# A change to a kernel

A Trainium2 kernel in raw Bass. Each change is traced through the code before it is run; then its result is given, and at the end why.

## The inputs

From the reference program:

~~~python
kernel_name = 'mk_seq_postln_d2_jaxref_r8_9ca7a5'
~~~

The reference program's inputs, by name, type and shape:

~~~text
L0_attn_x: float32 [8, 512, 128]
L0_attn_w_qkv: float32 [384, 128]
L0_attn_w_out: float32 [128, 128]
L0_attn_gamma: float32 [128]
L0_attn_beta: float32 [128]
L0_ffn_keys: float32 [16, 128]
L0_ffn_w1: float32 [16, 512, 128]
L0_ffn_b1: float32 [16, 512]
L0_ffn_w2: float32 [16, 128, 512]
L0_ffn_b2: float32 [16, 128]
L0_ffn_rw: float32 [16, 128]
L0_ffn_rb: float32 [16]
L1_attn_W_write: float32 [128, 128]
L1_attn_W_read: float32 [128, 128]
L1_attn_decay: float32 []
L1_attn_log_alpha: float32 []
L1_ffn_Wr: float32 [128, 8]
L1_ffn_Wg: float32 [8, 128, 512]
L1_ffn_Wu: float32 [8, 128, 512]
L1_ffn_Wd: float32 [8, 512, 128]
~~~

## The kernel

This version passes the check below. Parts that the changes do not touch are left out, as marked.

~~~python
from contextlib import ExitStack
import concourse.bass as bass
from concourse import mybir
F32 = mybir.dt.float32
BF16 = mybir.dt.bfloat16
U32 = mybir.dt.uint32
I32 = mybir.dt.int32
ALU = mybir.AluOpType
ACT = mybir.ActivationFunctionType
AX = mybir.AxisListType.X
P = 128
D = 128
B, L = 8, 512
T = L // P
NT = B * T
# ... lines 16 to 18 left out
WIN = [0, 96, 192, 288, 384]
QLO = [0, 112, 208, 304, 400, 512]
NW = len(WIN)
NQ = [QLO[w + 1] - QLO[w] for w in range(NW)]
# ... lines 23 to 25 left out
TILE = 256
S2 = TILE // P
HID = 512
NC_H = HID // P
CH = 512
E0, K0 = 16, 4
E1, K1 = 8, 2
# ... lines 33 to 48 stand in the diff
C_EVEN = C_CAUSAL + L
# ... lines 50 to 55 left out
PAIRS = max_tiles(E0, K0) // 2
class Chain:
    def __init__(self, eng, sem, base=0):
        self.eng, self.sem, self.base, self.n = eng, sem, base, 0
    def link(self, ins):
        ins.then_inc(self.sem, 1)
        self.n += 1
        self.eng.wait_ge(self.sem, self.base + self.n)
        return ins
# ... lines 65 to 70 left out
def bc(ap, axis, n):
    ap = ap.unsqueeze(axis)
    shape = list(ap.shape)
    shape[axis] = n
    return ap.to_broadcast(shape)
def program(nc, x_in, w_all, wq_s, wk_s, wv_t, wo_t, gamma, beta, keys_t, rw_t, rb, b1, b2,
            w_write, w_read_t, decay, log_alpha, wr, const, const_b, out):
    ctx = ExitStack()
    with ctx:
        scope = ctx
        def sb(name, shape, dt=F32):
            return scope.enter_context(nc.sbuf_tensor(name, shape, dt))
        def pb(name):
            return ctx.enter_context(nc.psum_tensor(name, [P, 512], F32))
        def sem(name):
            return ctx.enter_context(nc.semaphore(name))
        cf = sb("cf", [P, C_COLS])
        cb = sb("cb", [P, CB_COLS], BF16)
        ident = cf[:, C_IDENT:C_IDENT + P]
        neg_low = cf[:, C_NEG:C_NEG + 2]
        iota_e = cf[:, C_IOTA:C_IOTA + E0]
        base_e = cf[:, C_BASE:C_BASE + E0]
# ... lines 93 to 99 left out
        steps = cf[:, C_STEP:C_STEP + E0]
# ... lines 101 to 113 stand in the diff
        ones_f = sb("ones_f", [P, P])
# ... lines 115 to 121 left out
        dexp = sb("dexp", [P, 1])
# ... lines 123 to 133 stand in the diff
        y = sb("y", [P, T, D])
        stat2 = sb("stat2", [P, T, 6])
# ... lines 136 to 142 stand in the diff
        ix8 = sb("ix8", [P, T, 8], U32)
        dtop = sb("dtop", [P, T, K0])
        etop = sb("etop", [P, T, K0])
        ssum = sb("ssum", [P, T])
        rsum = sb("rsum", [P, T])
        idf = sb("idf", [P, T, K0])
# ... lines 149 to 153 left out
        slf = sb("slf", [P, T * K0])
# ... lines 155 to 157 left out
        ntile = sb("ntile", [P, E0])
        ntile_sum = sb("ntile_sum", [P, E0])
# ... lines 160 to 170 stand in the diff
        rstd = sb("rstd", [P, T])
# ... lines 172 to 182 left out
        rden = sb("rden", [P, G, 4])
# ... lines 184 to 192 stand in the diff
        hid = sb("hid", [P, NC_H, TILE])
        h_hi = sb("h_hi", [P, 2, NC_H, TILE], BF16)
        h_lo = sb("h_lo", [P, 2, NC_H, TILE], BF16)
        ysb = sb("ysb", [P, 2, S2, D])
# ... lines 197 to 204 stand in the diff
        stat3 = sb("stat3", [P, T, 6])
        mv3 = sb("mv3", [P, T, 2])
        ve3 = sb("ve3", [P, T])
# ... lines 208 to 217 stand in the diff
        proj = [pb("proj0"), pb("proj1")]
# ... lines 219 to 226 left out
        xt_bank, h_bank, y_bank = xbank, s_bank + t_bank, [avbank, proj[0]]
        v_bank, ws_bank, r_bank = avbank, t_bank, proj[0]
# ... lines 229 to 243 stand in the diff
                "s_ready max_done nm_ready nm_split st_ready exp_done av_ready ao_ready ao_turned "
# ... lines 245 to 260 stand in the diff
        scattered1 = pair_of("scattered1_")
        o_stored = pair_of("o_stored")
        raw_in = [sem("raw_in0"), sem("raw_in1")]
# ... lines 264 to 270 stand in the diff
        def experts_of(eng, n, p, count):
# ... lines 272 to 277 left out
        def over_tiles(eng, n, tile, ch=None, steps=0, use=True):
            more = more_pairs(eng, n)
            last_tile = 2 * more + 1
            def one(j, par, first, last, e_before, e):
# ... lines 282 to 301 left out
        def over_attention(eng, body, ch=None, steps=0):
# ... lines 303 to 316 left out
        def apart(eng):
            eng.nop(nofuse=True)
        block = ctx.enter_context(nc.Block())
        @block.sync
        def _(sp):
            for dst, src in [(xres[:, 0:T, :], x_tiles[:, 0:T, :]), (cf[:, 0:C_NMAT], const[:, 0:C_NMAT]),
# ... lines 323 to 327 left out
                sp.dma_start(dst, src).then_inc(loaded, 16)
            for dst, src in [(xres[:, T:NT, :], x_tiles[:, T:NT, :]), (wo[:, :], wo_t), (b1_sb[:, :], b1),
                             (wr_sb[:, :], wr), (cf[:, C_NMAT:C_COLS], const[:, C_NMAT:C_COLS])]:
# ... lines 331 to 337 stand in the diff
            def fill_tails(n):
                sp.wait_ge(tails_ready[n], 1)
# ... lines 340 to 346 stand in the diff
            def expert_tiles(n):
                def load(j, par):
                    row = sp.value_load(table[0:1, bass.ds(j, 1)], min_val=0, max_val=experts[n] * REGION - TILE)
# ... lines 350 to 355 stand in the diff
                        load(j + 2, par)
                sp.wait_ge(table_kept[n], 1)
# ... lines 358 to 387 stand in the diff
            def rstd_of(b):
                pool.wait_ge(var_ready, b + 1)
                pool.tensor_tensor(rstd[:, :], ve[:, :], nhalf, ALU.pow).then_inc(rstd_ready, 1)
            def low_of(win, w, g):
                pool.wait_ge(exp_done, G * win + g + 1)
                width = 4 * NQ[w]
# ... lines 394 to 405 stand in the diff
                        rstd_of(b + 2)
                    low_of(b * NW + w, w, 3)
                    if prev == 2 and w > 0:
# ... lines 409 to 420 stand in the diff
            def scatter(n, par, t, ks):
                for k in ks:
# ... lines 423 to 488 stand in the diff
            rstd_of_y(B)
            send(0, B - 2, 0)
            send(0, B - 1, 1)
            store_tiles(0)
# ... lines 493 to 507 stand in the diff
            ch = Chain(dve, dve_step)
            dve.wait_ge(loaded, 16 * LOADS)
            dve.wait_ge(init_done, 1)
            dve.tensor_tensor(keys2[:, :], keys_sb[:, 0, :], keys_sb[:, 0, :], ALU.mult).then_inc(keys_ready, 1)
# ... lines 512 to 613 left out
            def place(n, b, par):
                e_n, k_n = experts[n], top[n]
# ... lines 616 to 619 left out
                for k in range(k_n):
                    ins = dve.tensor_tensor(pr[:, :, k, 0:e_n], oh[:, :, k, :], r2[:, :, 0:e_n], ALU.mult)
                ch.link(ins)
# ... lines 623 to 631 stand in the diff
                ch.link(dve.tensor_copy(cnt[:, 0:e_n], xbank[:, 0:e_n]))
                dve.tensor_tensor(tails[0:1, 0:e_n], cnt[0:1, 0:e_n], base_e[0:1, 0:e_n], ALU.add).then_inc(tails_ready[n], 1)
# ... lines 634 to 643 left out
                ch.link(dve.tensor_scalar(tile_e[:, 2:3], tile_e[:, 2:3], float(TILE), None, ALU.mult))
                ch.link(dve.scalar_tensor_tensor(out=tile_e[:, 2:3], in0=tile_e[:, 0:1], scalar=float(REGION),
# ... lines 646 to 654 stand in the diff
                dve.tensor_copy(quads[0:1, :, 2:4], in_pairs[:, 1:PAIRS + 1, :])
                dve.tensor_copy(table[0:1, 0:2 * PAIRS + 2], xbank[0:1, P:P + 2 * PAIRS + 2])
                dve.tensor_copy(table[0:1, 2 * PAIRS + 2:2 * PAIRS + 3], xbank[0:1, 2 * P:2 * P + 1]).then_inc(table_kept[n], 1)
            def expert_tiles(n):
# ... lines 659 to 663 left out
                def split(j, par, half, src):
                    c = slice(2 * half, 2 * half + 2)
                    ch.link(dve.tensor_copy(h_hi[:, par, c, :], src[:, c, :]))
                    dve.tensor_tensor(h_lo[:, par, c, :], src[:, c, :], h_hi[:, par, c, :],
                                      ALU.subtract).then_inc(split_done[n], 1)
# ... lines 669 to 699 left out
# ... lines 700 to 724 stand in the diff
                        ch.link(ins)
                    else:
                        ins.then_inc(comb_done, 1)
                        dve.wait_ge(comb_done, B * n + b + 1)
            def y_stats():
                stats(lambda t: y[:, t, :], stat2, mv2, ve2, var2_ready)
            def norm_apply(count, dst, ready):
                dve.wait_ge(rstd2_ready, count)
                for t in range(T):
                    ins = dve.tensor_scalar(dst(t), y[:, t, :], mv2[:, t, 0:1], rstd2[:, t:t + 1],
                                            ALU.subtract, ALU.mult)
                ins.then_inc(ready, 1)
# ... lines 737 to 741 left out
            def linear_body(b, i, par, nxt, nxt2):
                def more(ks):
                    if nxt:
                        combine(0, b + 1, i + par + 1, 1 - par, ks)
                for e in range(T):
# ... lines 747 to 753 stand in the diff
                    y_stats()
                dve.wait_ge(reads_ready, b + 1)
                dve.scalar_tensor_tensor(out=y3[:, :, :].rearrange("p t d -> p (t d)"),
                                         in0=x2w[:, :, :].rearrange("p t d -> p (t d)"), scalar=2.0,
                                         in1=r_bank[:, :], op0=ALU.mult, op1=ALU.add).then_inc(y3_ready, 1)
                dve.wait_ge(y3_ready, b + 1)
                stats(lambda t: y3[:, t, :], stat3, mv3, ve3, var3_ready)
# ... lines 761 to 769 stand in the diff
# ... lines 770 to 778 left out
            def residual(b):
                dve.wait_ge(o_ready, b + 1)
                dve.scalar_tensor_tensor(out=y[:, :, :].rearrange("p t d -> p (t d)"),
                                         in0=xres[:, bass.ds(b * T, T), :].rearrange("p t d -> p (t d)"), scalar=2.0,
                                         in1=proj[0][:, :], op0=ALU.mult, op1=ALU.add).then_inc(y_ready, 1)
# ... lines 784 to 786 left out
            def normalise(b, i, par, kept=True):
# ... lines 788 to 794 stand in the diff
                    before, after = w > 0 or prev, w < NW - 1 or nxt
# ... lines 796 to 877 left out
# ... lines 878 to 884 stand in the diff
            dve.wait_ge(decay_ready, 1)
            dve.wait_ge(x1_kept, B)
            combine(0, 0, 1, 0, range(K0))
            y_stats()
# ... lines 889 to 895 stand in the diff
        @block.scalar
        def _(act):
# ... lines 898 to 916 left out
            def keep_turned(win, w):
                lo, hi = QLO[w], QLO[w + 1]
                act.wait_ge(ao_turned, win + 1)
                nc.scalar.copy(ao_t[:, lo:hi], ao_ps[:, 0:NQ[w]]).then_inc(ao_copied, 1)
            def probs(win, w, g):
# ... lines 922 to 926 left out
                nc.scalar.activation(prob_hi[:, g, 0:width], t_bank[g % 2][:, 0:width], ACT.Exp,
# ... lines 928 to 939 stand in the diff
# ... lines 940 to 944 left out
                    if w > 0 or prev:
                        keep_turned(win - 1, (w - 1) % NW)
                    if w in (0, 1, 3) and nxt:
# ... lines 948 to 953 stand in the diff
# ... lines 954 to 957 left out
                    if w == 2 and nxt:
                        half(b + 1, 4)
# ... lines 960 to 970 stand in the diff
            def expert_tiles(n):
                def hi_of(j, par):
                    act.wait_ge(g_turned[n], j + 1)
                    nc.scalar.copy(xt_hi[:, par, :], xt_bank[:, 0:TILE]).then_inc(xhi_done[n], 1)
                def tile(j, par, first, last, e_before, e):
                    if not last:
                        hi_of(j + 1, 1 - par)
                    if n == 0:
                        act.wait_ge(split_done[n], 2 * j)
                    else:
                        act.wait_ge(gated, NC_H * j)
                    for c in range(NC_H):
                        if n == 0:
                            if c % 2 == 0:
                                act.wait_ge(h_ready[n], 2 * j + c // 2 + 1)
                            ins = nc.scalar.activation(
                                act_out[:, c, :], h_bank[2 * par + c // 2][:, (c % 2) * TILE:(c % 2 + 1) * TILE],
                                ACT.Gelu, bias=b1_sb[:, bass.ds(e * NC_H + c, 1)])
                            if c % 2 == 1:
                                ins.then_inc(act_done[n], 1)
                        else:
                            act.wait_ge(h_ready[n], NC_H * j + c + 1)
                            nc.scalar.activation(act_out[:, c, :], h_bank[c][:, 0:TILE],
                                                 ACT.Silu).then_inc(act_done[n], 1)
                    if n == 1:
                        for half in range(2):
                            c = slice(2 * half, 2 * half + 2)
                            act.wait_ge(gated, NC_H * j + 2 * half + 2)
                            nc.scalar.copy(h_hi[:, par, c, :], hid[:, c, :]).then_inc(gated_high, 1)
                        if not first:
                            take_out(j - 1, 1 - par)
                def take_out(j, par):
                    act.wait_ge(yp_ready[n], j + 1)
                    act.wait_ge(y_stored[n][par], tile_rounds(j, par))
                    nc.scalar.copy(ysb[:, par, :, :], y_bank[par][:, 0:S2 * D].rearrange("p (s d) -> p s d", s=S2)
                                   ).then_inc(y_done[n], 1)
                act.wait_ge(table_kept[n], 1)
                hi_of(0, 0)
                last_tile, _ = over_tiles(act, n, tile, use=n == 0)
                if n == 1:
                    take_out(last_tile, 1)
            def keep_x2_turned(b):
                act.wait_ge(x2_turned, b + 1)
                nc.scalar.copy(x2_t[:, 1:L + 1], proj[1][:, :]).then_inc(x2_copied, 1)
            def linear_body(b, i, par, nxt, nxt2):
                act.wait_ge(vv_ready, b + 1)
                nc.scalar.copy(vv[:, :, :].rearrange("p t d -> p (t d)"), v_bank[:, :]).then_inc(vv_copied, 1)
                if nxt:
# ... lines 1019 to 1026 stand in the diff
            nc.scalar.activation(dlog[:, :], dexp[:, :], ACT.Ln, bias=1.0).then_inc(dlog_ready, 1)
            act.wait_ge(wc_ready, 1)
            nc.scalar.activation(wc[:, :], avbank[:, 0:D], ACT.Identity, scale=alpha[:, 0:1])
            act.wait_ge(init_done, 1)
# ... lines 1031 to 1033 left out
            values(0, 0)
# ... lines 1035 to 1047 stand in the diff
        @block.tensor
        def _(pe):
            pe.wait_ge(loaded, 16 * LOADS)
            pe.wait_ge(keys_ready, 1)
            pe.wait_ge(init_done, 1)
# ... lines 1053 to 1184 left out
# ... lines 1185 to 1191 stand in the diff
                for t in range(T):
                    ins = pe.matmul(dst[:, t, 0:experts[n]], x1_t[:, t * P:(t + 1) * P], (g_route, wr_sb)[n][:, :],
                                    start=True, stop=True)
                ins.then_inc(lg_ready[n], 1)
            def ranks(n, b, dst):
                e_n = experts[n]
# ... lines 1198 to 1207 left out
            def tile_table(n):
# ... lines 1209 to 1215 left out
                ins.then_inc(table_turned[n], 1)
# ... lines 1217 to 1230 stand in the diff
                def outputs(j, par, e):
                    pe.wait_ge(y_done[n], j)
                    for half in range(2):
                        pe.wait_ge(split_done[n], 2 * j + half + 1)
                        for k in range(S2):
# ... lines 1236 to 1242 stand in the diff
                    ins.then_inc(yp_ready[n], 1)
                def hidden(j, par, e):
                    pe.wait_ge(xlo_done[n], j + 1)
                    for c in range(NC_H):
                        if n == 0:
                            ins = hidden_chunk(h_bank[2 * par + c // 2][:, (c % 2) * TILE:(c % 2 + 1) * TILE], W1_AT, e, c, par)
                            if c % 2 == 1:
                                ins.then_inc(h_ready[n], 1)
                        else:
                            if not (type(j) is int and j == 0):
                                pe.wait_ge(gated, NC_H * j - NC_H + c + 1)
                            hidden_chunk(h_bank[c][:, 0:TILE], WG_AT, e, c, par)
# ... lines 1255 to 1260 stand in the diff
                turn_rows(2, 0)
# ... lines 1262 to 1278 left out
            def linear_body(b, i, par, nxt, nxt2):
                pe.wait_ge(x2_copied, b + 1)
                for e in range(T):
# ... lines 1282 to 1286 left out
                    if e >= 2:
                        pe.wait_ge(decayed, T * b + e - 1)
                    pe.matmul(ws_bank[e % 2][:, 0:L - e * P], x2_t[:, e * P:(e + 1) * P], x2_t[:, 1 + e * P:1 + L],
                              start=True, stop=True).then_inc(ws_ready, 1)
                pe.wait_ge(vv_copied, b + 1)
# ... lines 1292 to 1298 stand in the diff
                    turn_x2(b + 1)
# ... lines 1300 to 1330 left out
    row = np.arange(P)
# ... lines 1332 to 1399 left out
~~~

## The check

Each version is built for the chip and then run in the instruction-level simulator with its race detector on. The run must end, and the outputs must be finite and agree with the reference within bounds. A version can fail by a data race, a semaphore race, a deadlock, NaN or inf, wrong values, a read of memory that it has not written, or a refusal by the build. The simulator fills memory that was never written with NaN and refuses most reads of bytes that still belong to an earlier tile.

## Change 1, to the kernel above

~~~diff
--- before.py
+++ after.py
@@ -33,16 +33,19 @@
 REGION = B * L + TILE
 W_COLS = 2 * E0 * HID + 3 * E1 * HID
 CHUNKS = W_COLS // CH
-CPB = CHUNKS // B
+CHUNKS_0 = 2 * E0 * HID // CH
+CPB_0 = CHUNKS_0 // B
+CPB_1 = (CHUNKS - CHUNKS_0) // B
+XW = D + 1
 W1_AT, W2_AT = 0, E0 * HID
-WG_AT = 2 * E0 * HID
-WU_AT = WG_AT + E1 * HID
-WD_AT = WU_AT + E1 * HID
+WG_AT = 0
+WU_AT = E1 * HID
+WD_AT = 2 * E1 * HID
 SCALE = float(HD) ** -0.5
 DEPTH_SCALE = 12.0 ** -0.5
-DVE_STEPS = 26
+DVE_STEPS = 25
 STACK_BANK = [1, 1, 0, 1, 1, 0, 1, 0]
-DVE_STEPS_1 = 21
+DVE_STEPS_1 = 20
 DVE_STEPS_2 = 4
 C_IDENT, C_NEG, C_IOTA, C_BASE, C_NHALF, C_ROW, C_STEP = 0, 128, 130, 146, 162, 166, 167
 C_NMAT, C_CAUSAL = 183, 183 + L
@@ -101,13 +104,9 @@
         nmat = cf[:, C_NMAT:C_NMAT + L]
         even = cf[:, C_EVEN:C_EVEN + 1]
         causal = cf[:, C_CAUSAL:C_CAUSAL + L]
-        w_hi = sb("w_hi", [P, W_COLS], BF16)
-        w_lo = sb("w_lo", [P, W_COLS], BF16)
+        w0_hi = sb("w0_hi", [P, 2 * E0 * HID], BF16)
+        w0_lo = sb("w0_lo", [P, 2 * E0 * HID], BF16)
         w_raw = sb("w_raw", [P, 2, CH])
-        wqs = sb("wqs", [P, 512])
-        wks = sb("wks", [P, 512])
-        wv = sb("wv", [P, P])
-        wo = sb("wo", [P, P])
         gb = sb("gb", [P, 2])
         keys_sb = sb("keys_sb", [P, 2, E0])
         keys2 = sb("keys2", [P, E0])
@@ -123,11 +122,9 @@
         dlog = sb("dlog", [P, 1])
         alpha = sb("alpha", [P, 1])
         wc = sb("wc", [P, D])
-        zeros = sb("zeros", [P, S2 * D])
+        tail_rows = sb("tail_rows", [P, S2, XW])
+        decay_m = sb("decay_m", [P, L])
         xres = sb("xres", [P, NT, D])
-        sres = [sb("sres0", [P, NT, K0]), sb("sres1", [P, NT, K1])]
-        eres = [sb("eres0", [P, NT, K0]), sb("eres1", [P, NT, K1])]
-        gres = [sb("gres0", [P, NT, K0], U32), sb("gres1", [P, NT, K1], U32)]
         wres = sb("wres", [P, NT, K0])
         carry = [sb("carry0", [P, E0]), sb("carry1", [P, E1])]
         carry_b = [sb("carry0_b", [P, E0], BF16), sb("carry1_b", [P, E1], BF16)]
@@ -136,7 +133,7 @@
         mv2 = sb("mv2", [P, T, 2])
         ve2 = sb("ve2", [P, T])
         rstd2 = sb("rstd2", [P, T])
-        x1w = sb("x1w", [P, 2, T, D])
+        x1p = sb("x1p", [P, 2, T, K0, XW])
         x1_t = y[:, :, :].rearrange("p t d -> p (t d)")
         lg = sb("lg", [P, T, E0])
         mx8 = sb("mx8", [P, T, 8])
@@ -160,11 +157,14 @@
         past = sb("past", [P, E0])
         past_n = sb("past_n", [P, E0])
         tile_e = sb("tile_e", [P, 8])
-        shift = sb("shift", [P, E0])
         table = sb("table", [1, 2 * PAIRS + 3], I32)
         quads = sb("quads", [1, PAIRS, 4], I32)
         tails = sb("tails", [1, E0], I32)
         scope = ExitStack()
+        wqs = sb("wqs", [P, 512])
+        wks = sb("wks", [P, 512])
+        wv = sb("wv", [P, P])
+        wo = sb("wo", [P, P])
         stat = sb("stat", [P, T, 6])
         mv = sb("mv", [P, T, 2])
         ve = sb("ve", [P, T])
@@ -184,9 +184,13 @@
         ao = sb("ao", [P, D])
         ao_t = sb("ao_t", [P, L])
         scope.close()
+        scope = ctx
+        w1_hi = sb("w1_hi", [P, 3 * E1 * HID], BF16)
+        w1_lo = sb("w1_lo", [P, 3 * E1 * HID], BF16)
         scope = ExitStack()
-        choice = sb("choice", [P, NT * K0, E0])
-        xg = sb("xg", [P, 2, S2, D])
+        xg = sb("xg", [P, 2, S2, XW])
+        to_rows = sb("to_rows", [P, 2 * S2 * (PAIRS + 1)], U32)
+        to_now = sb("to_now", [P, 2, S2], U32)
         xt_hi = sb("xt_hi", [P, 2, TILE], BF16)
         xt_lo = sb("xt_lo", [P, 2, TILE], BF16)
         act_out = sb("act_out", [P, NC_H, TILE])
@@ -197,8 +201,7 @@
         b2_sb = sb("b2_sb", [P, E0, D])
         scope.close()
         scope = ExitStack()
-        gat = sb("gat", [P, 2, T, K0, D])
-        gidx = sb("gidx", [P, 2, T * K0], U32)
+        gat0 = sb("gat0", [P, 2, T, K0, D])
         wsel = sb("wsel", [P, T, K0])
         x2w = sb("x2w", [P, T, D])
         y3 = sb("y3", [P, T, D])
@@ -208,10 +211,15 @@
         rstd3 = sb("rstd3", [P, T])
         x2_t = sb("x2_t", [P, L + 1])
         vv = sb("vv", [P, T, D])
-        pm = sb("pm", [P, T, L])
-        decay_m = sb("decay_m", [P, L])
+        pm = [sb(f"pm{e}", [P, L - e * P]) for e in range(T)]
+        scope.close()
+        scope = ExitStack()
+        gat1 = sb("gat1", [P, 2, T, K1, D])
+        wsel1 = sb("wsel1", [P, T, K1])
         ow = sb("ow", [P, 2, T, D])
         scope.close()
+        gat, wsels = [gat0, gat1], [wsel, wsel1]
+        w_hi, w_lo = [w0_hi, w1_hi], [w0_lo, w1_lo]
         s_bank = [pb("s0"), pb("s1")]
         t_bank = [pb("t0"), pb("t1")]
         avbank = pb("avbank")
@@ -229,15 +237,16 @@
         tiles = [max_tiles(E0, K0), max_tiles(E1, K1)]
         experts = [E0, E1]
         top = [K0, K1]
-        xs = [nc.dram_tensor(f"xs{n}", [experts[n] * REGION, D], F32).ap() for n in range(2)]
-        ys = [nc.dram_tensor(f"ys{n}", [(tiles[n] + 2) * TILE, D], F32).ap() for n in range(2)]
+        xs = [nc.dram_tensor(f"xs{n}", [experts[n] * REGION, XW], F32).ap() for n in range(2)]
+        yt = [nc.dram_tensor(f"yt{n}", [B * L * top[n], D], F32).ap() for n in range(2)]
         (loaded, loaded_act, loaded_later, hi_done, lo_done, pool_step, dve_step, routes_ready, init_done, var_ready, rstd_ready, v_high, low_even, low_odd, gated, gated_high,
          xhat_ready, xhat_turned, xn_ready, proj_ready, half_ready, stack_ready, v_ready, v_copied,
          s_ready, max_done, nm_ready, nm_split, st_ready, exp_done, av_ready, ao_ready, ao_turned,
          ao_copied, o_ready, y_ready, var2_ready, rstd2_ready, x1_ready, x1_turned, x1_copied, x1_kept,
          stored, keys_ready, wc_ready, gamma_ready, decay_ready, expd_ready,
          y2_ready, var3_ready, rstd3_ready, x2_ready, x2_turned, x2_copied, vv_ready, vv_copied,
-         ws_ready, decayed, reads_ready, y3_ready, comb_done, out_ready, yf_ready, dlog_ready) = [
+         ws_ready, decayed, reads_ready, y3_ready, comb_done, out_ready, yf_ready, dlog_ready, x1_spread,
+         to_init) = [
             sem(n) for n in (
                 "loaded loaded_act loaded_later hi_done lo_done pool_step dve_step routes_ready init_done var_ready rstd_ready v_high low_even low_odd gated gated_high "
                 "xhat_ready xhat_turned xn_ready proj_ready half_ready stack_ready v_ready v_copied "
@@ -245,16 +254,17 @@
                 "ao_copied o_ready y_ready var2_ready rstd2_ready x1_ready x1_turned x1_copied x1_kept "
                 "stored keys_ready wc_ready gamma_ready decay_ready expd_ready "
                 "y2_ready var3_ready rstd3_ready x2_ready x2_turned x2_copied vv_ready vv_copied "
-                "ws_ready decayed reads_ready y3_ready comb_done out_ready yf_ready dlog_ready").split()]
+                "ws_ready decayed reads_ready y3_ready comb_done out_ready yf_ready dlog_ready x1_spread "
+                "to_init").split()]
         def pair_of(name):
             return [sem(name + "0"), sem(name + "1")]
         (lg_ready, d_ready, e_ready, mask_ready, rank_ready, rank_used, slots_ready, carry_ready, cnt_ready,
          table_ready, table_turned, table_kept, tails_ready, tails_stored, g_turned, xhi_done, xlo_done,
-         h_ready, act_done, split_done, yp_ready, y_done, tile_step, rows_ready, slot_settled) = [
+         h_ready, act_done, split_done, yp_ready, y_done, tile_step, to_ready, all_stored) = [
             pair_of(n) for n in (
                 "lg_ready d_ready e_ready mask_ready rank_ready rank_used slots_ready carry_ready cnt_ready "
                 "table_ready table_turned table_kept tails_ready tails_stored g_turned xhi_done xlo_done "
-                "h_ready act_done split_done yp_ready y_done tile_step rows_ready slot_settled").split()]
+                "h_ready act_done split_done yp_ready y_done tile_step to_ready all_stored").split()]
         xg_loaded = [pair_of("xg_loaded0_"), pair_of("xg_loaded1_")]
         y_stored = [pair_of("y_stored0_"), pair_of("y_stored1_")]
         gathered = [pair_of("gathered0_"), pair_of("gathered1_")]
@@ -264,7 +274,7 @@
         scattered = [sem("scattered0"), sem("scattered1")]
         x_tiles = x_in.rearrange("b (t p) d -> p (b t) d", p=P)
         def tile_rounds(j, par):
-            return 8 * (j - par)
+            return 8 * S2 * (j - par)
         def more_pairs(eng, n):
             return eng.value_load(table[0:1, 2 * PAIRS + 2:2 * PAIRS + 3], min_val=B * L * top[n] // (2 * TILE) - 1,
                                   max_val=tiles[n] // 2 - 1)
@@ -331,7 +341,7 @@
                 sp.dma_start(dst, src).then_inc(loaded_later, 16)
             for k in range(2):
                 sp.dma_start(w_raw[:, k, :], w_all[:, k * CH:(k + 1) * CH]).then_inc(raw_in[k], 16)
-            with sp.Fori(1, CHUNKS // 2) as c:
+            with sp.Fori(1, CHUNKS_0 // 2 + 1) as c:
                 for k in range(2):
                     sp.wait_ge(lo_done, 2 * c + k - 1)
                     sp.dma_start(w_raw[:, k, :], w_all[:, bass.ds((2 * c + k) * CH, CH)]).then_inc(raw_in[k], 16)
@@ -340,7 +350,7 @@
                 for e in range(experts[n]):
                     row = sp.value_load(tails[0:1, e:e + 1], min_val=e * REGION, max_val=e * REGION + B * L)
                     sp.dma_start(xs[n][bass.ds(row, TILE), :].rearrange("(p s) d -> p (s d)", s=S2),
-                                 zeros[:, :]).then_inc(tails_stored[n], 16)
+                                 tail_rows[:, :, :].rearrange("p s d -> p (s d)")).then_inc(tails_stored[n], 16)
                 sp.wait_ge(tails_stored[n], 16 * experts[n])
                 for par in range(2):
                     sp.wait_ge((scattered, scattered1)[n][par], 8 * B * T * top[n])
@@ -350,6 +360,10 @@
                     sp.dma_start(xg[:, par, :, :].rearrange("p s d -> p (s d)"),
                                  xs[n][bass.ds(row, TILE), :].rearrange("(p s) d -> p (s d)", s=S2)
                                  ).then_inc(xg_loaded[n][par], 16)
+                    with nc.allow_non_contiguous_dma(reason="one word of each row"):
+                        sp.dma_start(to_rows[:, bass.ds(S2 * j, S2)],
+                                     xs[n][bass.ds(row, TILE), D:XW].bitcast(U32).rearrange("(p s) o -> p (s o)", s=S2)
+                                     ).then_inc(xg_loaded[n][par], 16)
                 def tile(j, par, first, last, e_before, e):
                     if not last:
                         sp.wait_ge(g_turned[n], j + 1)
@@ -358,30 +372,54 @@
                 load(0, 0)
                 load(1, 1)
                 over_tiles(sp, n, tile, use=False)
-                with sp.Fori(more_pairs(sp, n) + 1, tiles[n] // 2 + 1) as p:
-                    for par in range(2):
-                        sp.dma_start(ys[n][bass.ds((2 * p + par) * TILE, TILE), :].rearrange("(p s) d -> p (s d)", s=S2),
-                                     zeros[:, :]).then_inc(slot_settled[n], 16)
+            def load_outputs(n, b):
+                sp.dma_start(gat[n][:, b % 2, :, :, :],
+                             yt[n][b * L * top[n]:(b + 1) * L * top[n], :].rearrange("(t p k) d -> p t k d", t=T, p=P)
+                             ).then_inc(gathered[n][b % 2], 16)
             sp.wait_ge(x1_ready, B)
             sp.dma_start(b2_sb[:, :, :].rearrange("p e d -> p (e d)"), b2.to_broadcast([P, E0 * D])).then_inc(loaded, 16)
             fill_tails(0)
             expert_tiles(0)
+            sp.wait_ge(all_stored[0], 1)
+            for b in range(2):
+                load_outputs(0, b)
+            for b in range(B):
+                if b + 2 < B:
+                    sp.wait_ge(comb_done, b + 1)
+                    load_outputs(0, b + 2)
+                for c in range(CHUNKS_0 + CPB_1 * b + 2, min(CHUNKS_0 + CPB_1 * (b + 1) + 2, CHUNKS)):
+                    sp.wait_ge(lo_done, c - 1)
+                    sp.dma_start(w_raw[:, c % 2, :], w_all[:, c * CH:(c + 1) * CH]).then_inc(raw_in[c % 2], 16)
             fill_tails(1)
             expert_tiles(1)
+            sp.wait_ge(all_stored[1], 1)
+            for b in range(2):
+                load_outputs(1, b)
             for b in range(B):
+                if b + 2 < B:
+                    sp.wait_ge(comb_done, B + b + 1)
+                    load_outputs(1, b + 2)
                 sp.wait_ge(out_ready, b + 1)
                 sp.dma_start(out[b].rearrange("(t p) d -> p t d", p=P), ow[:, b % 2, :, :]).then_inc(o_stored[b % 2], 16)
             for par in range(2):
                 sp.wait_ge(o_stored[par], 8 * B)
         @block.gpsimd
         def _(pool):
+            def rows_from(n):
+                k_n = top[n]
+                for par in range(2):
+                    ins = pool.iota(x1p[:, par, :, 0:k_n, D:XW].bitcast(I32), [[P * k_n, T], [1, k_n]],
+                                    base=(par - 2) * L * k_n, channel_multiplier=k_n)
+                return ins
             pool.memset(nm_t[:, :], 0.0)
             pool.memset(prob_hi[:, :, :], 1.0)
             pool.memset(prob_lo[:, :, :], 0.0)
             for n in range(2):
                 pool.memset(carry[n][:, :], 0.0)
                 pool.memset(carry_b[n][:, :], 0.0)
-            pool.memset(zeros[:, :], 0.0)
+            pool.memset(tail_rows[:, :, 0:D], 0.0)
+            pool.iota(tail_rows[:, :, D:XW].bitcast(I32), [[1, S2]], base=B * L * K0, channel_multiplier=S2)
+            rows_from(0)
             pool.memset(ones_f[:, :], 1.0)
             pool.memset(v2[:, :, :, :, HD:V1], 1.0).then_inc(init_done, 1)
             pool.wait_ge(loaded, 16 * LOADS)
@@ -394,12 +432,12 @@
                 pool.tensor_tensor(prob_lo[:, g, 0:width], prob[:, g % 2, 0:width], prob_hi[:, g, 0:width],
                                    ALU.subtract).then_inc(low_odd, 1)
             def body(b, i, par, prev, nxt, nxt2):
-                done = 0
                 for w in range(NW):
                     low_of(b * NW + w, w, 1)
                     if prev == 2 and w > 0:
                         if w == 1:
                             pool.wait_ge(slots_ready[0], b - 1)
+                            pool.wait_ge(x1_spread, b - 1)
                             apart(pool)
                         scatter(0, par, w - 1, range(0, K0 // 2))
                     if w == 3 and nxt2:
@@ -409,12 +447,11 @@
                         scatter(0, par, w - 1, range(K0 // 2, K0))
                     if w == 1 and prev:
                         rstd_of_y(b)
-                    for k in range(done, done + (2 if w >= 2 * NW - CPB else 1)):
-                        pool.wait_ge(hi_done, CPB * b + k + 1)
-                        at = (b * CPB + k) * CH
-                        pool.tensor_tensor(w_lo[:, bass.ds(at, CH)], w_raw[:, (par * CPB + k) % 2, :],
-                                           w_hi[:, bass.ds(at, CH)], ALU.subtract).then_inc(lo_done, 1)
-                        done = k + 1
+                    if w < CPB_0:
+                        pool.wait_ge(hi_done, CPB_0 * b + w + 1)
+                        at = (b * CPB_0 + w) * CH
+                        pool.tensor_tensor(w0_lo[:, bass.ds(at, CH)], w_raw[:, w % 2, :],
+                                           w0_hi[:, bass.ds(at, CH)], ALU.subtract).then_inc(lo_done, 1)
             def rstd_of_y(count):
                 pool.wait_ge(var2_ready, count)
                 pool.tensor_tensor(rstd2[:, :], ve2[:, :], nhalf, ALU.pow).then_inc(rstd2_ready, 1)
@@ -423,66 +460,51 @@
                     at = t * top[n] + k
                     pool.indirect_dma_start(
                         out=xs[n][:, :], out_offset=bass.IndirectOffsetOnAxis(sidx[:, par, at:at + 1], 0),
-                        in_=x1w[:, par, t, :], in_offset=None).then_inc((scattered, scattered1)[n][par], 16)
+                        in_=x1p[:, par, t, k, :], in_offset=None).then_inc((scattered, scattered1)[n][par], 16)
             def send(n, b, par):
                 pool.wait_ge(slots_ready[n], b + 1)
+                pool.wait_ge(x1_spread, B * n + b + 1)
                 apart(pool)
                 for t in range(T):
                     scatter(n, par, t, range(top[n]))
             def rstd_of_y3(b):
                 pool.wait_ge(var3_ready, b + 1)
                 pool.tensor_tensor(rstd3[:, :], ve3[:, :], nhalf, ALU.pow).then_inc(rstd3_ready, 1)
-            def gather(n, b, par):
-                gather_rows(n, b, par)
-                fetch(n, par, 0, T * top[n])
-            def gather_rows(n, b, par):
-                k_n = top[n]
-                apart(pool)
-                pool.tensor_copy(gidx[:, par, 0:T * k_n].rearrange("p (t k) -> p t k", t=T),
-                                 gres[n][:, bass.ds(b * T, T), :]).then_inc(pool_step, 1)
-                pool.wait_ge(pool_step, B * n + b + 1)
-                apart(pool)
-            def fetch(n, par, lo, hi):
-                k_n = top[n]
-                for at in range(lo, hi):
-                    pool.indirect_dma_start(
-                        out=gat[:, par, at // k_n, at % k_n, :], out_offset=None, in_=ys[n][:, :],
-                        in_offset=bass.IndirectOffsetOnAxis(gidx[:, par, at:at + 1], 0)).then_inc(gathered[n][par], 16)
+            def low_weights(b, i, par, k):
+                c = CPB_1 * b + k
+                pool.wait_ge(hi_done, CHUNKS_0 + c + 1)
+                pool.tensor_tensor(w1_lo[:, bass.ds(c * CH, CH)], w_raw[:, (par * CPB_1 + k) % 2, :],
+                                   w1_hi[:, bass.ds(c * CH, CH)], ALU.subtract).then_inc(lo_done, 1)
             def linear_body(b, i, par, nxt, nxt2):
-                if nxt2:
-                    pool.wait_ge(comb_done, b + 1)
-                    gather_rows(0, b + 2, par)
-                    fetch(0, par, 0, 2)
                 if nxt:
                     rstd_of_y(B + b + 2)
-                if nxt2:
-                    fetch(0, par, 2, 4)
                 rstd_of_y3(b)
-                if nxt2:
-                    fetch(0, par, 4, T * K0)
+                for k in range(CPB_1):
+                    low_weights(b, i, par, k)
                 send(1, b, par)
             def final_body(b, i, par, nxt, nxt2):
-                if nxt:
-                    pool.wait_ge(comb_done, B + b)
-                    gather(1, b + 1, 1 - par)
                 rstd_of_y(2 * B + b + 1)
             def store_tiles(n):
-                def rows(j):
-                    return ys[n][bass.ds(j * TILE, TILE), :].rearrange("(p s) d -> p (s d)", s=S2)
                 def tile(j, par, first, last, e_before, e):
+                    pool.wait_ge(xg_loaded[n][par], tile_rounds(j, par) + 16 * S2)
+                    pool.wait_ge(y_stored[n][par], tile_rounds(j, par))
+                    pool.tensor_copy(to_now[:, par, :], to_rows[:, bass.ds(S2 * j, S2)]).then_inc(to_ready[n], 1)
+                    pool.wait_ge(to_ready[n], j + 1)
                     pool.wait_ge(y_done[n], j + 1)
                     apart(pool)
-                    pool.dma_start(rows(j), ysb[:, par, :, :].rearrange("p s d -> p (s d)")).then_inc(y_stored[n][par], 16)
-                    pool.sem_inc(slot_settled[n], 16)
+                    for s in range(S2):
+                        pool.indirect_dma_start(
+                            out=yt[n][:, :], out_offset=bass.IndirectOffsetOnAxis(to_now[:, par, s:s + 1], 0),
+                            in_=ysb[:, par, s, :], in_offset=None, bounds_check=B * L * top[n] - 1,
+                            oob_is_err=False).then_inc(y_stored[n][par], 16)
                 pool.wait_ge(table_kept[n], 1)
                 over_tiles(pool, n, tile, use=False)
             def outputs_stored(n):
                 more = more_pairs(pool, n)
                 for par in range(2):
-                    pool.wait_ge(y_stored[n][par], 16 * more + 16)
-                pool.wait_ge(slot_settled[n], 16 * (tiles[n] + 2))
-                pool.wait_ge(xg_loaded[n][0], 16 * more + 32)
-                pool.wait_ge(rows_ready[n], 1)
+                    pool.wait_ge(y_stored[n][par], 16 * S2 * more + 16 * S2)
+                pool.wait_ge(xg_loaded[n][0], 16 * S2 * more + 32 * S2)
+                pool.sem_inc(all_stored[n], 1)
             rstd_of(0)
             rstd_of(1)
             over_attention(pool, body)
@@ -493,15 +515,11 @@
             outputs_stored(0)
             apart(pool)
             pool.memset(x2_t[:, 0:1], 0.0).then_inc(init_done, 1)
-            gather(0, 0, 0)
-            gather_rows(0, 1, 1)
-            fetch(0, 1, 0, 8)
+            rows_from(1).then_inc(to_init, 1)
             rstd_of_y(B + 1)
-            fetch(0, 1, 8, T * K0)
             over_batches(pool, linear_body)
             store_tiles(1)
             outputs_stored(1)
-            gather(1, 0, 0)
             over_batches(pool, final_body)
         @block.vector
         def _(dve):
@@ -623,9 +641,9 @@
                 ch.link(dve.tensor_reduce(slf[:, 0:T * k_n].rearrange("p (t k) -> p t k", t=T),
                                           pr[:, :, 0:k_n, 0:e_n], AX.X, ALU.add))
                 dve.tensor_copy(sidx[:, par, 0:T * k_n], slf[:, 0:T * k_n]).then_inc(slots_ready[n], 1)
-                dve.tensor_copy(eres[n][:, bass.ds(b * T, T), :], idf[:, :, 0:k_n])
-                ch.link(dve.tensor_copy(sres[n][:, bass.ds(b * T, T), :],
-                                        slf[:, 0:T * k_n].rearrange("p (t k) -> p t k", t=T)))
+            def next_rows(n, par):
+                rows = x1p[:, par, :, 0:top[n], D:XW].bitcast(I32)
+                dve.tensor_scalar(rows, rows, 2 * L * top[n], None, ALU.add)
             def tile_table(n):
                 e_n = experts[n]
                 dve.wait_ge(cnt_ready[n], 1)
@@ -646,9 +664,6 @@
                                                  in1=tile_e[:, 2:3], op0=ALU.mult, op1=ALU.add))
                 dve.tensor_tensor(tile_e[:, 4:5], tile_e[:, 0:1], tile_e[:, 3:4], ALU.mult)
                 dve.tensor_tensor(tile_e[:, 5:6], tile_e[:, 2:3], tile_e[:, 3:4], ALU.mult).then_inc(table_ready[n], 1)
-                ch.link(dve.tensor_tensor(shift[:, 0:e_n], ntile_sum[:, 0:e_n], ntile[:, 0:e_n], ALU.subtract))
-                ch.link(dve.tensor_scalar(shift[:, 0:e_n], shift[:, 0:e_n], float(TILE), None, ALU.mult))
-                ch.link(dve.tensor_tensor(shift[:, 0:e_n], shift[:, 0:e_n], base_e[:, 0:e_n], ALU.subtract))
                 dve.wait_ge(table_turned[n], 1)
                 in_pairs = xbank[0:1, 0:P].rearrange("o (p two) -> o p two", two=2)
                 dve.tensor_copy(quads[0:1, :, 0:2], in_pairs[:, 0:PAIRS, :])
@@ -700,25 +715,15 @@
                 else:
                     dve.wait_ge(split_done[n], 2 * last_tile + 2)
                     apart(dve)
-            def output_rows(n):
-                e_n, m = experts[n], NT * top[n]
-                sel_e = choice[:, 0:m, 0:e_n]
-                ch.link(dve.tensor_tensor(sel_e, bc(iota_e[:, 0:e_n], 1, m),
-                                          bc(eres[n][:, :, :].rearrange("p t k -> p (t k)"), 2, e_n), ALU.is_equal))
-                ch.link(dve.tensor_tensor(sel_e, sel_e, bc(shift[:, 0:e_n], 1, m), ALU.mult))
-                rows = eres[n][:, :, :].rearrange("p t k -> p (t k)")
-                ch.link(dve.tensor_reduce(rows, sel_e, AX.X, ALU.add))
-                ch.link(dve.tensor_tensor(rows, rows, sres[n][:, :, :].rearrange("p t k -> p (t k)"), ALU.add))
-                dve.tensor_copy(gres[n][:, :, :].rearrange("p t k -> p (t k)"), rows).then_inc(rows_ready[n], 1)
             def combine(n, b, count, par, ks):
-                k_n = top[n]
+                k_n, wsel = top[n], wsels[n]
                 if 0 in ks:
-                    ch.link(dve.tensor_copy(wsel[:, :, 0:k_n], wres[:, bass.ds(b * T, T), 0:k_n]))
-                    dve.wait_ge(gathered[n][par], 16 * T * k_n * count)
+                    ch.link(dve.tensor_copy(wsel[:, :, :], wres[:, bass.ds(b * T, T), 0:k_n]))
+                    dve.wait_ge(gathered[n][par], 16 * count)
                 for k in ks:
                     for t in range(T):
                         before = xres[:, b * T + t, :] if k == 0 else y[:, t, :]
-                        ins = dve.scalar_tensor_tensor(out=y[:, t, :], in0=gat[:, par, t, k, :],
+                        ins = dve.scalar_tensor_tensor(out=y[:, t, :], in0=gat[n][:, par, t, k, :],
                                                        scalar=wsel[:, t, k:k + 1], in1=before,
                                                        op0=ALU.mult, op1=ALU.add)
                     if k < k_n - 1:
@@ -747,7 +752,7 @@
                     if e == 2:
                         more((0, 1))
                     dve.wait_ge(ws_ready, T * b + e + 1)
-                    dve.tensor_tensor(pm[:, e, 0:L - e * P], ws_bank[e % 2][:, 0:L - e * P],
+                    dve.tensor_tensor(pm[e][:, :], ws_bank[e % 2][:, 0:L - e * P],
                                       decay_m[:, 0:L - e * P], ALU.mult).then_inc(decayed, 1)
                 more((2, 3))
                 if nxt:
@@ -761,9 +766,11 @@
                 if nxt:
                     x2_apply(b + 1)
                 dve.wait_ge(scattered1[par], 16 * T * K1 * i)
+                dve.wait_ge(to_init, 1)
+                next_rows(1, par)
                 dve.wait_ge(rstd3_ready, b + 1)
                 for t in range(T):
-                    ins = dve.tensor_scalar(x1w[:, par, t, :], y3[:, t, :], mv3[:, t, 0:1], rstd3[:, t:t + 1],
+                    ins = dve.tensor_scalar(x1p[:, par, t, 0, 0:D], y3[:, t, :], mv3[:, t, 0:1], rstd3[:, t:t + 1],
                                             ALU.subtract, ALU.mult)
                 ins.then_inc(x1_ready, 1)
                 take_logits(1, b)
@@ -788,7 +795,8 @@
                 if kept:
                     dve.wait_ge(x1_kept, b - 1)
                 dve.wait_ge(scattered[par], 16 * T * K0 * i)
-                norm_apply(b + 1, lambda t: x1w[:, par, t, :], x1_ready)
+                next_rows(0, par)
+                norm_apply(b + 1, lambda t: x1p[:, par, t, 0, 0:D], x1_ready)
             def body(b, i, par, prev, nxt, nxt2):
                 for w in range(NW):
                     win = b * NW + w
@@ -878,7 +886,6 @@
             take_ranks(0, B - 1, rk_ps)
             place(0, B - 1, 1)
             tile_table(0)
-            output_rows(0)
             expert_tiles(0)
             dve.wait_ge(expd_ready, 1)
             dve.tensor_tensor(decay_m[:, :], decay_m[:, :], causal, ALU.mult).then_inc(decay_ready, 1)
@@ -889,7 +896,6 @@
             x2_apply(0)
             over_batches(dve, counted(linear_body, DVE_STEPS_1))
             tile_table(1)
-            output_rows(1)
             expert_tiles(1)
             dve.wait_ge(x1_kept, 2 * B)
             over_batches(dve, counted(final_body, DVE_STEPS_2))
@@ -928,12 +934,16 @@
                                      scale=SCALE).then_inc(exp_done, 1)
             def keep(b, par):
                 nc.scalar.copy(xres[:, bass.ds(b * T, T), :],
-                               x1w[:, par, :, :]).then_inc(x1_kept, 1)
+                               x1p[:, par, :, 0, 0:D]).then_inc(x1_kept, 1)
+            def spread(n, par):
+                for t in range(T):
+                    ins = nc.scalar.copy(x1p[:, par, t, 1:top[n], 0:D],
+                                         bc(x1p[:, par, t, 0, 0:D], 1, top[n] - 1))
+                ins.then_inc(x1_spread, 1)
             def copy_x1(b):
                 act.wait_ge(x1_turned, b + 1)
                 nc.scalar.copy(x1_t, proj[0][:, :]).then_inc(x1_copied, 1)
             def body(b, i, par, prev, nxt, nxt2):
-                done = 0
                 for w in range(NW):
                     win = b * NW + w
                     if w == 0 and nxt:
@@ -948,6 +958,7 @@
                         half(b + 1, (0, 1, None, 7)[w])
                     if w == 2 and prev:
                         copy_x1(b - 1)
+                        spread(0, 1 - par)
                     probs(win, w, 2)
                     probs(win, w, 3)
                     if w == 4 and prev:
@@ -960,11 +971,10 @@
                         half(b + 1, 5)
                     if w == 3 and nxt:
                         values(b + 1, 1 - par)
-                    for k in range(done, done + (2 if w >= 2 * NW - CPB else 1)):
-                        act.wait_ge(raw_in[(par * CPB + k) % 2], 16 * (CPB * i + (par * CPB + k) // 2 + 1))
-                        nc.scalar.copy(w_hi[:, bass.ds((b * CPB + k) * CH, CH)],
-                                       w_raw[:, (par * CPB + k) % 2, :]).then_inc(hi_done, 1)
-                        done = k + 1
+                    if w < CPB_0:
+                        act.wait_ge(raw_in[w % 2], 16 * (CPB_0 // 2 * b + w // 2 + 1))
+                        nc.scalar.copy(w0_hi[:, bass.ds((b * CPB_0 + w) * CH, CH)],
+                                       w_raw[:, w % 2, :]).then_inc(hi_done, 1)
             def route(n, b):
                 act.wait_ge(d_ready[n], b + 1)
                 nc.scalar.activation(etop[:, :, 0:top[n]], dtop[:, :, 0:top[n]], ACT.Exp).then_inc(e_ready[n], 1)
@@ -1019,8 +1029,14 @@
                     keep_x2_turned(b + 1)
                 act.wait_ge(x1_turned, B + b + 1)
                 nc.scalar.copy(x1_t, xbank[:, :]).then_inc(x1_copied, 1)
+                spread(1, par)
                 keep(b, par)
                 route(1, b)
+                for k in range(CPB_1):
+                    at = par * CPB_1 + k
+                    act.wait_ge(raw_in[at % 2], 16 * (CHUNKS_0 // 2 + CPB_1 * i + at // 2 + 1))
+                    nc.scalar.copy(w1_hi[:, bass.ds((CPB_1 * b + k) * CH, CH)],
+                                   w_raw[:, at % 2, :]).then_inc(hi_done, 1)
             nc.scalar.activation(dexp[:, :], dec[:, 0:1], ACT.Exp, scale=-1.0).then_inc(gamma_ready, 1)
             nc.scalar.activation(alpha[:, :], dec[:, 1:2], ACT.Exp).then_inc(gamma_ready, 1)
             act.wait_ge(gamma_ready, 2)
@@ -1035,13 +1051,14 @@
             over_attention(act, body)
             keep_turned(B * NW - 1, NW - 1)
             copy_x1(B - 1)
+            spread(0, 1)
             route(0, B - 1)
             keep(B - 1, 1)
-            expert_tiles(0)
             act.wait_ge(dlog_ready, 1)
-            act.wait_ge(init_done, 2)
             act.wait_ge(loaded_later, 16 * LOADS_LATER)
             nc.scalar.activation(decay_m[:, :], nmat, ACT.Exp, scale=dlog[:, 0:1]).then_inc(expd_ready, 1)
+            expert_tiles(0)
+            act.wait_ge(init_done, 2)
             keep_x2_turned(0)
             over_batches(act, linear_body)
             expert_tiles(1)
@@ -1185,7 +1202,7 @@
             def turn_x1(count, par, bank):
                 pe.wait_ge(x1_ready, count)
                 for t in range(T):
-                    ins = pe.transpose(bank[:, t * P:(t + 1) * P], x1w[:, par, t, :], ident)
+                    ins = pe.transpose(bank[:, t * P:(t + 1) * P], x1p[:, par, t, 0, 0:D], ident)
                 ins.then_inc(x1_turned, 1)
             def logits(n, b, dst):
                 pe.wait_ge(x1_copied, B * n + b + 1)
@@ -1217,14 +1234,14 @@
                 pe.wait_ge(table_kept[n], 1)
             def expert_tiles(n):
                 def turn_rows(j, par):
-                    pe.wait_ge(xg_loaded[n][par], 8 * (j - par) + 16)
+                    pe.wait_ge(xg_loaded[n][par], tile_rounds(j, par) + 16 * S2)
                     pe.wait_ge(xlo_done[n], j)
                     for k in range(S2):
-                        ins = pe.transpose(xt_bank[:, k * P:(k + 1) * P], xg[:, par, k, :], ident)
+                        ins = pe.transpose(xt_bank[:, k * P:(k + 1) * P], xg[:, par, k, 0:D], ident)
                     ins.then_inc(g_turned[n], 1)
                 def hidden_chunk(dst, w_at, e, c, par):
                     at = e * HID + (w_at + c * P)
-                    w_h, w_l = w_hi[:, bass.ds(at, P)], w_lo[:, bass.ds(at, P)]
+                    w_h, w_l = w_hi[n][:, bass.ds(at, P)], w_lo[n][:, bass.ds(at, P)]
                     pe.matmul(dst, w_h, xt_hi[:, par, :], start=True, stop=False)
                     pe.matmul(dst, w_h, xt_lo[:, par, :], start=False, stop=False)
                     return pe.matmul(dst, w_l, xt_hi[:, par, :], start=False, stop=True)
@@ -1236,7 +1253,7 @@
                             dst, rows = y_bank[par][:, k * D:(k + 1) * D], slice(k * P, (k + 1) * P)
                             for c in (2 * half, 2 * half + 1):
                                 at = e * HID + ((W2_AT, WD_AT)[n] + c * D)
-                                w_h, w_l = w_hi[:, bass.ds(at, D)], w_lo[:, bass.ds(at, D)]
+                                w_h, w_l = w_hi[n][:, bass.ds(at, D)], w_lo[n][:, bass.ds(at, D)]
                                 for m, (x, w) in enumerate(((h_hi, w_h), (h_hi, w_l), (h_lo, w_h))):
                                     ins = pe.matmul(dst, x[:, par, c, rows], w, start=(c == 0 and m == 0 and k == 0),
                                                     stop=True, skip_group_check=True)
@@ -1255,6 +1272,7 @@
                             hidden_chunk(h_bank[c][:, TILE:2 * TILE], WU_AT, e, c, par).then_inc(h_ready[n], 1)
                 more = more_pairs(pe, n)
                 e0, e1 = experts_of(pe, n, 0, 2)
+                pe.wait_ge(lo_done, (CHUNKS_0, CHUNKS)[n])
                 turn_rows(0, 0)
                 turn_rows(1, 1)
                 hidden(0, 0, e0)
@@ -1292,7 +1310,7 @@
                 for c in range(T):
                     pe.wait_ge(decayed, T * b + c + 1)
                     for e in range(c + 1):
-                        ins = pe.matmul(r_bank[:, c * P:(c + 1) * P], pm[:, e, (c - e) * P:(c - e + 1) * P],
+                        ins = pe.matmul(r_bank[:, c * P:(c + 1) * P], pm[e][:, (c - e) * P:(c - e + 1) * P],
                                         vv[:, e, :], start=e == 0, stop=e == c)
                 ins.then_inc(reads_ready, 1)
                 if nxt:
~~~

### Trace

1. Hunks in order:
- Constants: `CHUNKS_0`=32, `CPB_0`=4, `CPB_1`=3, `XW`=129, `WG_AT`=0, `DVE_STEPS` 25 and 20.
- Weights split into `w0_*` (persistent) and `w1_*` (after the attention scope). `wqs/wks/wv/wo` enter the attention scope.
- New: `tail_rows`, persistent `decay_m`, `x1p`, `to_rows`, `to_now`, `gat0/1`, `wsel1`, `pm[e]`, DRAM `yt`.
- New semaphores: `x1_spread`, `to_init`, `to_ready`, `all_stored`. `tile_rounds`=16(j−par).
- SP: chunk loop to 33, `to_rows` load, `load_outputs`, late chunks.
- Pool: iotas, `low_weights`, scatter into `yt`; gathers removed.
- DVE: `next_rows`; links removed in `place` and `tile_table`; `output_rows` removed.
- ACT: `spread`, `w1_hi` copies, `decay_m` earlier.
- PE: new views and a `lo_done` wait.

2. Space, in bytes. Persistent: +12416 (`x1p`) +2048 +8 −2304 −64 −5120 = +6984. Expert scope: −8192 +16 +about 672, so about −7500, leaving about 31400. Linear scope loses 2048+3072+4096+128. Attention gains 5120 but no longer sits on 49152 of `w1`. No phase grows.

3. Row numbers. The iota gives (par−2)·L·k + t·P·k + p·k + slot, and `next_rows` adds 2Lk. For n=0: b=0 gives 0, b=1 gives 2048, b=2 gives 4096, b=7 gives 14336, plus at most 2047. That is the `(t p k)` order `load_outputs` reads at b·L·k. Values stay below 2^24, exact in the fp32 ALU. The negative patterns are overwritten before any DMA reads them. Tail indices start at 16384, beyond both bounds (16383, 8191), and `oob_is_err=False` drops them.

4. Ordering of column D. `rows_from(0)` precedes the `init_done` memset, and DVE waits for `init_done` 1. `next_rows(0)` follows `wait_ge(scattered[par], 16*T*K0*i)`. It is followed by the `x1_ready` increment on the same FIFO queue, which leads through `x1_turned` and `x1_spread` to the scatter. Could `rows_from(1)` overwrite rows still being scattered? SP waits for `scattered` in `fill_tails(0)` before the `xg` loads, and pool waits for `xg_loaded`. DVE then waits for `to_init`.

5. `spread`. It runs after `wait_ge(x1_turned, …)`, so slot 0 is written and the earlier scatters of that parity are done. Attention trip b spreads batch b−1, giving count b; the tail `spread(0, 1)` gives 8. Pool at b=2 scatters batch 0 and waits for 1; the two `send` calls wait for 7 and 8; n=1 waits for 9..16. The DVE rewrite of slot 0 two batches later waits on scatters that themselves waited for `x1_spread`.

6. Early weight chunks. `Fori(1, 17)` ends with chunks 32 and 33, waiting for `lo_done` 31 and 32, which pool reaches at b=7, w=2 and w=3. ACT chunk 4b+w waits 16(2b+w//2+1); b=7, w=3 gives 256, the sixteenth odd chunk.

7. Late weight chunks. SP loads 34–36 at b=0 and only 55 at b=7, each waiting c−1. ACT at b=0, k=2 waits `raw_in[0]` ≥16·18 (chunk 34). At b=7, k=2 (at=5) it waits `raw_in[1]` ≥16·28 (chunk 55). Is there a cycle? ACT's k=2 needs chunk 34+3b, which needs pool's k=0 of batch b. That needs `rstd_of_y(B+b+2)`, so combine of b+1, whose load SP issued at the start of step b−1. SP's `comb_done` b+1 is earlier still. No cycle forms. PE waits for `lo_done` 32 and 56, the totals.

8. `xg_loaded`. Two DMAs share it, and the waits are 32 (j=0,1), 64 (j=2,3). The next pair is issued only after `g_turned` j+1, which follows PE's wait, so the count passes each multiple of 32 with both transfers landed. The final wait 32·more+64 covers the extra prefetch. That prefetch index is at most 2·PAIRS, inside `to_rows`' 4(PAIRS+1) words. Each j has its own words, so no load overwrites an unread slot.

9. `to_now` and `ysb`. Pool at j=2 waits `y_stored[0]` ≥32, both scatters of tile 0, before rewriting `to_now[:,0]`. It waits for `to_ready` and `y_done` before the new scatters. ACT's `take_out` uses the same `tile_rounds`. The DVE take-out for n=0 is left out.

10. Padding tile. `tile_e[:,5:6]` is multiplied by `tile_e[:,3:4]`; if that is a validity flag (its writer is left out), an odd tile count makes the last tile repeat row 0 and rewrite tile 0's `yt` rows. Is that an unordered double write? The last tile is at least 2·15+1 (n=1), and pool waited for tile 0's stores at j=2. The values written are the same.

11. `gathered`. One DMA of 16 per batch; combine waits 16·count: batch 0 count 1, batch 1 count 1, batch 2 count 2. The load of b+2 follows `comb_done` b+1, or B+b+1 for n=1. The first loads follow `all_stored`, raised after the last stores and the prefetch, so `gat` overlays an idle expert scope. The final body's combine call is left out.

12. The `wsel` copy precedes the `gathered` wait; what does it overlay? Expert offsets, taking PAIRS near 40: `act_out` about 4784–8880, `hid` to 12976, `h_hi` to 17072.
- `wsel1` at 8192 lies in `act_out`. For n=1 DVE has waited for `split_done` 2·last+2, which comes after the last Silu and gating.
- `wsel` at 16384 lies in `h_hi[:,1]`, which PE reads for the last tile. ACT takes outputs only for n=1, so `y_done[0]` comes from DVE after `yp_ready`; those lines are left out, and the printed lines show no conflict.

13. Removed links. `place` loses one link and both step constants drop by one, which agrees. The seven links in `tile_table` and `output_rows` lie outside the counted bodies. `wait_ge(table_turned)` remains after the `table_ready` ops. The removed pool waits on `slot_settled` and `rows_ready` go with their producers.

14. `decay_m` is persistent now, so its earlier write aliases nothing; DVE waits for `expd_ready`. `init_done` 2 still precedes `keep_x2_turned(0)`. `pm[e]` has width L−eP, and PE reads columns up to (c−e+1)P ≤ L−eP.

15. Legality. No GpSimd or DMA operand is in PSUM, and both sides of the `to_rows` DMA are U32. It has two one-word runs per partition, far below 65,535 descriptors per engine. Whether the builder accepts the iota's trailing unit dimension, the Trainium skill does not say. The host packing of `w_all`, and any later use of `wv` or `wo`, are left out.

16. Weighing. Every printed count agrees and no certain fault appeared. The riskiest new access is the bounds-checked scatter into `yt` through `to_now`. It is closed by `pool.wait_ge(y_stored[n][par], tile_rounds(j, par))` and `pool.wait_ge(to_ready[n], j + 1)`. The remaining risks are a build refusal of a new operand form, then an aliasing race in unseen lines. The version is expected to pass.

Verdict before the run: it passes the check (chance of passing: 66 in 100).

### Result

The version passed the check. It also gave the right result on a Trainium2 chip.

## Why change 1 passed

A near version failed with a semaphore race:

~~~text
SemaphoreRace: PE (I-11166) waits for semaphore $216 xg_loaded0_0 >= 16, which can be met by SP (I-339) (incremented it to 16) and also by SP (I-344) (incremented it to 32): on hardware the wait may pass after either.
~~~

From that version to this one:

~~~diff
--- before.py
+++ after.py
@@ -239,5 +239,5 @@
         top = [K0, K1]
         xs = [nc.dram_tensor(f"xs{n}", [experts[n] * REGION, XW], F32).ap() for n in range(2)]
-        yt = [nc.dram_tensor(f"yt{n}", [B * L * top[n] + TILE, D], F32).ap() for n in range(2)]
+        yt = [nc.dram_tensor(f"yt{n}", [B * L * top[n], D], F32).ap() for n in range(2)]
         (loaded, loaded_act, loaded_later, hi_done, lo_done, pool_step, dve_step, routes_ready, init_done, var_ready, rstd_ready, v_high, low_even, low_odd, gated, gated_high,
          xhat_ready, xhat_turned, xn_ready, proj_ready, half_ready, stack_ready, v_ready, v_copied,
@@ -496,5 +496,6 @@
                         pool.indirect_dma_start(
                             out=yt[n][:, :], out_offset=bass.IndirectOffsetOnAxis(to_now[:, par, s:s + 1], 0),
-                            in_=ysb[:, par, s, :], in_offset=None).then_inc(y_stored[n][par], 16)
+                            in_=ysb[:, par, s, :], in_offset=None, bounds_check=B * L * top[n] - 1,
+                            oob_is_err=False).then_inc(y_stored[n][par], 16)
                 pool.wait_ge(table_kept[n], 1)
                 over_tiles(pool, n, tile, use=False)
@@ -1234,5 +1235,5 @@
             def expert_tiles(n):
                 def turn_rows(j, par):
-                    pe.wait_ge(xg_loaded[n][par], 8 * (j - par) + 16)
+                    pe.wait_ge(xg_loaded[n][par], tile_rounds(j, par) + 16 * S2)
                     pe.wait_ge(xlo_done[n], j)
                     for k in range(S2):
~~~

The easiest place to break was `xg_loaded[n][par]`. The change adds a second DMA to `load`, the `to_rows` transfer, and both DMAs end in `.then_inc(xg_loaded[n][par], 16)`. A tile now adds 32, so every waiter has to count 32 per round. The line that keeps TensorE right is `pe.wait_ge(xg_loaded[n][par], tile_rounds(j, par) + 16 * S2)` with `tile_rounds` returning `8 * S2 * (j - par)`: 32 for j=0 and 1, 64 for j=2 and 3. SP issues tile j+2's pair only after `sp.wait_ge(g_turned[n], j + 1)`, which follows that wait, so the value cannot be filled by a later pair.

The near version kept `8 * (j - par) + 16`, which is 16 at j=0. The message names this: PE I-11166 waits for `xg_loaded0_0 >= 16`, which either I-339 or I-344 can meet, the two DMAs of `load(0, 0)`, the `xg` load and the `to_rows` load, which are the first two that SP issues on that semaphore. The transposes could then read `xg` before it had landed. In the kernel before the change the same wait was sound, because each `load` issued one DMA.

The rule comes from the message and from the Trainium skill, "DMA: Bandwidth & Descriptors": HWDGE completion is not FIFO per issuing engine, and two DMAs in flight on one semaphore can fill each other's count. Harm on a chip from the near version is likely; not run.

The trace in hindsight. The forecast was right. Step 8 decided it: two DMAs share `xg_loaded`, the waits are 32 and 64, and the next pair follows `g_turned`. Step 16 named the `yt` scatter as riskiest; the near version's message points to the `xg_loaded` count.

Step 2's "+6984" is right: `zeros` took 1024 bytes and `tail_rows` takes 1032, and the three arrays `sres`, `eres`, `gres` took 768 each, so the terms are 12416+2048+8−2304−64−5120 = 6984, which holds;

Steps 9 to 12 and 15 rested on left-out lines; steps 2 and 12 took PAIRS near 40 as a guess. The pass settles the build's acceptance of the iota form and the `wsel` overlay doubt for this run.

To carry over. When a change adds a second DMA that increments an existing semaphore while the first can still be in flight, recount every wait for that round on that semaphore so it covers both transfers in full, and check that the next round's DMAs are issued only after that wait has passed or after the transfers it counts have completed.
